# A change to a kernel

A Trainium2 kernel in Tile for eight cores. Each change is traced through the code before it is run; then its result is given, and at the end why.

## The inputs

From the reference program:

~~~python
kernel_name = 'mk_conv_attn_hybrid_d2_conv_nchw384_r2_262ab9'
~~~

The reference program's inputs, by name, type and shape, before any split over the cores:

~~~text
x: bfloat16 [32, 192, 32, 32]
L0_conv_w_qkv: bfloat16 [576, 192]
L0_conv_b_qkv: bfloat16 [576]
L0_conv_temperature: bfloat16 [8, 1, 1]
L0_conv_w_proj: bfloat16 [192, 192]
L0_conv_b_proj: bfloat16 [192]
L1_attn_Wq: bfloat16 [192, 192]
L1_attn_Wk: bfloat16 [192, 192]
L1_attn_Wv: bfloat16 [192, 192]
L1_ffn_W1: bfloat16 [768, 192]
L1_ffn_b1: bfloat16 [768]
L1_ffn_W2: bfloat16 [192, 768]
L1_ffn_b2: bfloat16 [192]
~~~

## The kernel

This version passes the check below.

~~~python
import concourse.bass as bass
import concourse.tile as tile
from concourse import mybir
from concourse.libnrt import PhysicalAddress
from concourse.replica_groups import get_dma_mask_from_physical, logical_to_physical_core_id
BF = mybir.dt.bfloat16
F32 = mybir.dt.float32
AF = mybir.ActivationFunctionType
OP = mybir.AluOpType
AX = mybir.AxisListType
ROUNDS = 4
OUT_DEPTH = 3
N = 1024
SCALE = 192.0 ** -0.5
QB, QEPS = 128.0, 1e-5
def input_shard_spec():
    return {}
def kernel(tc, ins, outs):
    nc = tc.nc
    out = outs[0]
    from contextlib import ExitStack
    with ExitStack() as es:
        const = es.enter_context(tc.sbuf_pool(name="const", bufs=1))
        setup = es.enter_context(tc.sbuf_pool(name="setup", bufs=1))
        psg = es.enter_context(tc.psum_pool(name="psg", bufs=3))
        pss = es.enter_context(tc.psum_pool(name="pss", bufs=2))
        pso = es.enter_context(tc.psum_pool(name="pso", bufs=1))
        def ps_tile(shape, dt=F32):
            return psg.tile(shape, dt, name="ps", tag="ps")
        onesf = const.tile([128, 128], F32, name="onesf")
        nc.vector.memset(onesf[:], 1.0)
        ident = const.tile([128, 128], BF, name="ident")
        identf = const.tile([128, 128], F32, name="identf")
        nc.gpsimd.affine_select(out=identf[:], in_=onesf[:], pattern=[[1, 128]], compare_op=OP.is_equal,
                                fill=0.0, base=0, channel_multiplier=-1)
        nc.vector.tensor_copy(out=ident[:], in_=identf[:])
        temp = ins["L0_conv_temperature"]
        tempb = const.tile([96, 2], BF, name="tempb")
        for hd in range(8):
            nc.gpsimd.dma_start(
                out=tempb[24 * (hd % 4):24 * (hd % 4) + 24, hd // 4:hd // 4 + 1],
                in_=temp[hd, :, :].to_broadcast([24, 1]),
            )
        pid_sp = nc.sync.partition_id()
        pid_pl = nc.gpsimd.partition_id()
        pid_act = nc.scalar.partition_id()
        x = ins["x"]
        xxb = [const.tile([128, 2, N], BF, name=f"xx{j}") for j in range(2)]
        xx = [xxb[j % 2] for j in range(ROUNDS)]
        def load_x(j):
            src = x[bass.ds(pid_sp + 8 * j, 1), :, :, :].rearrange("b (k p) h w -> p (b k) (h w)", p=96)
            nc.sync.dma_start(out=xx[j][0:96, :, :], in_=src)
        load_x(0)
        w_qkv = ins["L0_conv_w_qkv"]
        b_qkv = ins["L0_conv_b_qkv"]
        wnat = setup.tile([96, 4, 192], BF, name="wnat")
        nc.scalar.dma_start(out=wnat[:], in_=w_qkv[0:384, :].rearrange("(m p) c -> p m c", p=96))
        wqkT = const.tile([97, 2, 384], BF, name="wqkT")
        nc.scalar.dma_start(out=wqkT[96:97, 1, :], in_=b_qkv[0:384].unsqueeze(0))
        wv0 = const.tile([96, 2, 194], BF, name="wv0")
        nc.scalar.dma_start(out=wv0[:, :, 0:192], in_=w_qkv[384:576, :].rearrange("(m p) c -> p m c", p=96))
        nc.scalar.dma_start(out=wv0[:, :, 192:193], in_=b_qkv[384:576].rearrange("(m p) -> p m", p=96).unsqueeze(2))
        wpn = setup.tile([96, 2, 192], BF, name="wpn")
        nc.scalar.dma_start(out=wpn[:], in_=ins["L0_conv_w_proj"][:, :].rearrange("(m p) c -> p m c", p=96))
        addI = const.tile([97, 2, 192], F32, name="addI")
        addrow = const.tile([97, 192], BF, name="addrow")
        nc.scalar.dma_start(out=addrow[96:97, :], in_=ins["L0_conv_b_proj"][:].unsqueeze(0))
        wq, wk, wvd = ins["L1_attn_Wq"], ins["L1_attn_Wk"], ins["L1_attn_Wv"]
        wqk = const.tile([128, 2, 384], BF, name="wqk")
        for lo, src in ((0, wq[:, 0:128]), (128, wk[:, 0:128]), (256, wq[:, 128:160]), (288, wk[:, 128:160]),
                        (320, wq[:, 160:192]), (352, wk[:, 160:192])):
            nc.sync.dma_start(out=wqk[0:96, :, lo:lo + src.shape[1]], in_=src.rearrange("(k p) o -> p k o", p=96))
        wvl = const.tile([128, 2, 192], BF, name="wvl")
        nc.sync.dma_start(out=wvl[0:96], in_=wvd[:, :].rearrange("(k p) o -> p k o", p=96))
        w1n = setup.tile([128, 6, 192], BF, name="w1n")
        nc.sync.dma_start(out=w1n[:], in_=ins["L1_ffn_W1"][:, :].rearrange("(m p) c -> p m c", p=128))
        w2n = setup.tile([96, 2, 768], BF, name="w2n")
        nc.sync.dma_start(out=w2n[:], in_=ins["L1_ffn_W2"][:, :].rearrange("(m p) c -> p m c", p=96))
        w1T = const.tile([128, 2, 768], BF, name="w1T")
        nc.gpsimd.memset(w1T[96:128], 0.0)
        nc.sync.dma_start(out=w1T[96:97, 1, :], in_=ins["L1_ffn_b1"][:].unsqueeze(0))
        b2r = const.tile([128, 1, 192], BF, name="b2r")
        nc.sync.dma_start(out=b2r[:, 0, :], in_=ins["L1_ffn_b2"][:].unsqueeze(0).to_broadcast([128, 192]))
        load_x(1)
        for i, eng in ((0, nc.vector), (1, nc.gpsimd)):
            eng.memset(xx[i][96:128].bitcast(F32), 0.0)
            eng.memset(xx[i][96:97, 1, :], 1.0)
        for w in (wqk, wvl):
            nc.vector.memset(w[96:128], 0.0)
        xTb = [const.tile([128, 8, 194], BF, name=f"xTb{i}") for i in range(2)]
        Vb = [const.tile([128, 8, 6, 33], BF, name=f"Vb{i}") for i in range(2)]
        for i in range(2):
            nc.vector.memset(xTb[i][:, :, 192:193], 1.0)
            nc.vector.memset(Vb[i][:, :, :, 32:33], 1.0)
        xT2b = [const.tile([128, 2, N], BF, name=f"xT2b{i}") for i in range(2)]
        for i in range(2):
            nc.gpsimd.memset(xT2b[i][96:128].bitcast(F32), 0.0)
            nc.gpsimd.memset(xT2b[i][96:97, 1, :], 1.0)
        xnT = const.tile([128, 2, N], BF, name="xnT")
        nc.gpsimd.memset(xnT[96:128].bitcast(F32), 0.0)
        MTb = [const.tile([128, 2, 192], BF, name=f"MT{i}") for i in range(2)]
        kzb = [const.tile([128, N], BF, name=f"kz45{i}") for i in range(2)]
        for i in range(2):
            nc.gpsimd.memset(MTb[i][96:128], 0.0)
            for r in (32, 96):
                nc.gpsimd.memset(kzb[i][r:r + 32].bitcast(F32), 0.0)
        hmask = const.tile([128, 2], F32, name="hmask")
        for r in range(4):
            nc.vector.memset(hmask[32 * r:32 * r + 32, r % 2:r % 2 + 1], 1.0)
            nc.vector.memset(hmask[32 * r:32 * r + 32, 1 - r % 2:2 - r % 2], 0.0)
        ones_bf = const.tile([128, 1], BF, name="ones_bf")
        nc.vector.memset(ones_bf[:], 1.0)
        ones_row = const.tile([1, 128], F32, name="ones_row")
        nc.vector.memset(ones_row[:], 1.0)
        mhalf = const.tile([128, 8], F32, name="mhalf")
        nc.vector.memset(mhalf[:], -0.5)
        nc.gpsimd.memset(addI[:], 0.0)
        nc.gpsimd.affine_select(out=addI[0:96, 0, 0:96], in_=onesf[0:96, 0:96], pattern=[[1, 96]],
                                compare_op=OP.is_equal, fill=0.0, base=0, channel_multiplier=-1)
        nc.gpsimd.affine_select(out=addI[0:96, 1, 96:192], in_=onesf[0:96, 0:96], pattern=[[1, 96]],
                                compare_op=OP.is_equal, fill=0.0, base=0, channel_multiplier=-1)
        nc.vector.tensor_copy(out=addI[96:97, 1, :], in_=addrow[96:97, :])
        bmask = const.tile([96, 4, 24], F32, name="bmask")
        nc.gpsimd.memset(bmask[:], 0.0)
        nc.gpsimd.affine_select(out=bmask[:], in_=bmask[:], pattern=[[-24, 4], [0, 24]], compare_op=OP.is_ge,
                                fill=-30000.0, base=0, channel_multiplier=1)
        nc.gpsimd.affine_select(out=bmask[:], in_=bmask[:], pattern=[[24, 4], [0, 24]], compare_op=OP.is_ge,
                                fill=-30000.0, base=23, channel_multiplier=-1)
        for k in range(2):
            pw = ps_tile([96, 384], BF)
            for m in range(4):
                nc.tensor.transpose(pw[:, 96 * m:96 * m + 96], wnat[:, m, 96 * k:96 * k + 96], ident[0:96, 0:96])
            nc.vector.tensor_copy(out=wqkT[0:96, k, :], in_=pw[:])
        wpT = const.tile([96, 2, 192], BF, name="wpT")
        pw = ps_tile([96, 2, 192], BF)
        for k in range(2):
            for m in range(2):
                nc.tensor.transpose(pw[:, k, 96 * m:96 * m + 96], wpn[:, m, 96 * k:96 * k + 96], ident[0:96, 0:96])
        nc.vector.tensor_copy(out=wpT[:], in_=pw[:])
        grp = const.tile([128, 32], F32, name="grp")
        for g in range(6):
            nc.gpsimd.memset(grp[:, 6 * g:min(6 * g + 6, 32)], float(g))
        mygrp = const.tile([128, ROUNDS], F32, name="mygrp")
        vmask = const.tile([128, ROUNDS, 32], F32, name="vmask")
        valid = const.tile([128, ROUNDS], F32, name="valid")
        for j in range(ROUNDS):
            nc.gpsimd.tensor_copy(out=mygrp[:, j:j + 1], in_=grp[:, bass.ds(pid_pl + 8 * j, 1)])
            nc.vector.tensor_scalar(out=vmask[:, j, :], in0=grp[:], scalar1=mygrp[:, j:j + 1], scalar2=None,
                                    op0=OP.is_equal)
        nc.vector.tensor_scalar(out=valid[:], in0=mygrp[:], scalar1=5.0, scalar2=None, op0=OP.is_lt)
        def group_mean(wn, P, M, gs, nm):
            C = wn.shape[2]
            rows = setup.tile([P, M], F32, name=f"rows{nm}")
            nc.vector.tensor_reduce(out=rows[:], in_=wn[:], axis=AX.X, op=OP.add)
            ridx = setup.tile([P, M], F32, name=f"ridx{nm}")
            nc.gpsimd.iota(ridx[:], pattern=[[P, M]], base=0, channel_multiplier=1,
                           allow_small_or_imprecise_dtypes=True)
            ge = setup.tile([P, M, 6], F32, name=f"ge{nm}")
            for g in range(6):
                nc.vector.tensor_scalar(out=ge[:, :, g], in0=ridx[:], scalar1=float(gs * g) - 0.5, scalar2=None,
                                        op0=OP.is_gt)
            ind = setup.tile([P, M, 5], F32, name=f"ind{nm}")
            nc.vector.tensor_sub(out=ind[:], in0=ge[:, :, 0:5], in1=ge[:, :, 1:6])
            ok = setup.tile([P, M], F32, name=f"ok{nm}")
            nc.vector.tensor_scalar(out=ok[:], in0=ge[:, :, 5], scalar1=-1.0, scalar2=1.0, op0=OP.mult, op1=OP.add)
            iT2 = setup.tile([5, M * P], F32, name=f"iT{nm}")
            nc.gpsimd.memset(iT2[:], 1.0)
            nc.gpsimd.affine_select(out=iT2[:], in_=iT2[:], pattern=[[1, M * P]], compare_op=OP.is_ge, fill=0.0,
                                    base=0, channel_multiplier=-gs)
            nc.gpsimd.affine_select(out=iT2[:], in_=iT2[:], pattern=[[-1, M * P]], compare_op=OP.is_ge, fill=0.0,
                                    base=gs - 1, channel_multiplier=gs)
            pg = ps_tile([5, 1])
            for m in range(M):
                nc.tensor.matmul(pg[:], lhsT=ind[:, m, :], rhs=rows[:, m:m + 1], start=(m == 0), stop=(m == M - 1))
            gm = setup.tile([5, 1], F32, name=f"gm{nm}")
            nc.vector.tensor_scalar(out=gm[:], in0=pg[:], scalar1=-1.0 / (gs * C), scalar2=None, op0=OP.mult)
            pm = ps_tile([P, M])
            for m in range(M):
                nc.tensor.matmul(pm[:, m:m + 1], lhsT=iT2[:, P * m:P * m + P], rhs=gm[:], start=True, stop=True)
            nmean = setup.tile([P, M], F32, name=f"nmean{nm}")
            nc.vector.tensor_copy(out=nmean[:], in_=pm[:])
            wb = setup.tile([P, M, C], BF, name=f"wb{nm}")
            for m in range(M):
                nc.scalar.activation(out=wb[:, m, :], in_=wn[:, m, :], func=AF.Sign, bias=nmean[:, m:m + 1],
                                     scale=ok[:, m:m + 1])
            return wb
        w2T = const.tile([128, 6, 192], BF, name="w2T")
        def ffn_weights():
            wb1 = group_mean(w1n, 128, 6, 153, "1")
            for k in range(2):
                pw = ps_tile([96, 768], BF)
                for m in range(6):
                    nc.tensor.transpose(pw[:, 128 * m:128 * m + 128], wb1[:, m, 96 * k:96 * k + 96], ident[:])
                nc.vector.tensor_copy(out=w1T[0:96, k, :], in_=pw[:])
            wb2 = group_mean(w2n, 96, 2, 38, "2")
            for m in range(6):
                pw = ps_tile([128, 192], BF)
                for a in range(2):
                    nc.tensor.transpose(pw[:, 96 * a:96 * a + 96], wb2[:, a, 128 * m:128 * m + 128], ident[0:96, 0:96])
                nc.vector.tensor_copy(out=w2T[:, m, :], in_=pw[:])
        work = es.enter_context(tc.sbuf_pool(name="work", bufs=2, reuse_waits="tile"))
        nbias = const.tile([128, 1], F32, name="nbias")
        nc.vector.memset(nbias[:], 0.0)
        def layernorm(src, dst, lo, n, nm, engs):
            st = work.tile([128, n, 6], F32, name=f"st{nm}")
            mv = work.tile([128, n, 2], F32, name=f"mv{nm}")
            for i in range(n):
                nc.vector.bn_stats(out=st[:, i, :], in_=src[:, lo + i, :])
            for i in range(n):
                nc.vector.bn_aggr(out=mv[:, i, :], in_=st[:, i, :])
            ve = work.tile([128, n], F32, name=f"ve{nm}")
            nc.vector.tensor_scalar(out=ve[:], in0=mv[:, :, 1], scalar1=1e-5, scalar2=None, op0=OP.add)
            rs = work.tile([128, n], F32, name=f"rs{nm}")
            nc.gpsimd.tensor_tensor(out=rs[:], in0=ve[:], in1=mhalf[:, 0:n], op=OP.pow)
            nm_ = work.tile([128, n], F32, name=f"nm{nm}")
            nc.vector.scalar_tensor_tensor(out=nm_[:], in0=mv[:, :, 0], scalar=-1.0, in1=rs[:], op0=OP.mult, op1=OP.mult)
            for i in range(n):
                engs[i % len(engs)].tensor_scalar(out=dst[:, lo + i, :], in0=src[:, lo + i, :], scalar1=rs[:, i:i + 1],
                                        scalar2=nm_[:, i:i + 1], op0=OP.mult, op1=OP.add)
        def l0(j):
            xT = xTb[j % 2]
            for hf in range(2):
                p = ps_tile([128, 4, 256], BF)
                for q in range(4):
                    nt = 4 * hf + q
                    for k in range(2):
                        nc.tensor.transpose(p[:, q, 96 * k:96 * k + 96], xx[j][0:96, k, 128 * nt:128 * nt + 128],
                                            ident[0:96, 0:96])
                nc.vector.tensor_copy(out=xT[:, 4 * hf:4 * hf + 4, 0:192], in_=p[:, :, 0:192])
                yield
            pG = ps_tile([97, 2, 193])
            for a in range(2):
                for nt in range(8):
                    nc.tensor.matmul(pG[:, a, :], lhsT=xT[:, nt, 96 * a:96 * a + 97], rhs=xT[:, nt, 0:193],
                                     start=(nt == 0), stop=(nt == 7))
                yield
            gs = work.tile([97, 2, 194], BF, name="gs", bufs=1)
            nc.vector.tensor_copy(out=gs[:, :, 0:193], in_=pG[:])
            yield
            ts = work.tile([97, 2, 384], BF, name="ts")
            pp = work.tile([97, 2, 384], BF, name="pp", bufs=1)
            for a in range(2):
                pT = ps_tile([97, 384])
                for k in range(2):
                    nc.tensor.matmul(pT[:], lhsT=gs[0:96 + k, k, 96 * a:96 * a + 97], rhs=wqkT[0:96 + k, k, :],
                                     start=(k == 0), stop=(k == 1))
                nc.vector.tensor_copy(out=ts[0:96 + a, a, :], in_=pT[0:96 + a, :])
                nc.vector.tensor_mul(out=pp[0:96 + a, a, :], in0=pT[0:96 + a, :], in1=wqkT[0:96 + a, a, :])
            yield
            psq = ps_tile([96, 4])
            for blk in range(4):
                for k in range(2):
                    nc.tensor.matmul(psq[:, blk:blk + 1], lhsT=pp[0:96 + k, k, 96 * blk:96 * blk + 96],
                                     rhs=ones_bf[0:96 + k, :], start=(k == 0), stop=(k == 1))
            sq = work.tile([96, 4], F32, name="sq")
            nc.vector.tensor_scalar(out=sq[:], in0=psq[:], scalar1=1e-24, scalar2=None, op0=OP.max)
            rn = work.tile([96, 4], F32, name="rn")
            nc.gpsimd.tensor_tensor(out=rn[:], in0=sq[:], in1=mhalf[0:96, 0:4], op=OP.pow)
            rqt = work.tile([96, 2], F32, name="rqt")
            nc.vector.tensor_mul(out=rqt[:], in0=rn[:, 0:2], in1=tempb[:])
            yield
            pS = ps_tile([96, 2, 96])
            for b in range(2):
                for k in range(2):
                    nc.tensor.matmul(pS[:, b, :], lhsT=ts[0:96 + k, k, 192 + 96 * b:288 + 96 * b],
                                     rhs=wqkT[0:96 + k, k, 96 * b:96 * b + 96], start=(k == 0), stop=(k == 1))
            sT = work.tile([96, 2, 96], BF, name="sT")
            for b in range(2):
                nc.vector.tensor_scalar(out=sT[:, b, :], in0=pS[:, b, :], scalar1=rn[:, 2 + b:3 + b], scalar2=None,
                                        op0=OP.mult)
            yield
            pS2 = ps_tile([96, 2, 96], BF)
            for b in range(2):
                nc.tensor.transpose(pS2[:, b, :], sT[:, b, :], ident[0:96, 0:96])
            z = work.tile([96, 2, 96], F32, name="z", bufs=1)
            for b in range(2):
                nc.vector.scalar_tensor_tensor(out=z[:, b, :], in0=pS2[:, b, :], scalar=rqt[:, b:b + 1],
                                               in1=bmask[:].rearrange("p a b -> p (a b)"), op0=OP.mult, op1=OP.add)
            yield
            nm = work.tile([96, 2], F32, name="nmx")
            nc.vector.tensor_reduce(out=nm[:], in_=z[:], axis=AX.X, op=OP.max, negate=True)
            E = work.tile([96, 2, 96], F32, name="E", bufs=1)
            rsum = work.tile([96, 2], F32, name="rsum")
            for b in range(2):
                nc.scalar.activation(out=E[:, b, :], in_=z[:, b, :], func=AF.Exp, bias=nm[:, b:b + 1],
                                     accum_out=rsum[:, b:b + 1])
            rinv = work.tile([96, 2], F32, name="rinv")
            nc.vector.reciprocal(out=rinv[:], in_=rsum[:])
            A = work.tile([96, 2, 96], BF, name="A")
            for b in range(2):
                nc.vector.tensor_scalar(out=A[:, b, :], in0=E[:, b, :], scalar1=rinv[:, b:b + 1], scalar2=None,
                                        op0=OP.mult)
            yield
            pB = ps_tile([96, 2, 192])
            for b in range(2):
                nc.tensor.matmul(pB[:, b, :], lhsT=A[:, b, :], rhs=wpT[:, b, :], start=True, stop=True)
            Bs = work.tile([96, 2, 192], BF, name="Bs")
            nc.vector.tensor_copy(out=Bs[:], in_=pB[:])
            yield
            pM = ps_tile([97, 2, 192])
            for a in range(2):
                for b in range(2):
                    nc.tensor.matmul(pM[:, a, :], lhsT=wv0[:, b, 96 * a:96 * a + 97], rhs=Bs[:, b, :],
                                     start=(b == 0), stop=(b == 1))
            MT = MTb[j % 2]
            nc.vector.tensor_add(out=MT[0:97], in0=pM[:], in1=addI[:])
            yield
            tb = work.tile([128, 8, 192], BF, name="tb")
            xn = work.tile([128, 8, 192], BF, name="xn", bufs=1)
            S[j]["tb"], S[j]["xn"] = tb, xn
            for pr in range(4):
                pt = ps_tile([128, 2, 192])
                for q in range(2):
                    nt = 2 * pr + q
                    for k in range(2):
                        nc.tensor.matmul(pt[:, q, :], lhsT=xx[j][:, k, 128 * nt:128 * nt + 128],
                                         rhs=MT[:, k, :], start=(k == 0), stop=(k == 1))
                nc.vector.tensor_copy(out=tb[:, 2 * pr:2 * pr + 2, :], in_=pt[:])
                yield
                if pr % 2 == 1:
                    layernorm(tb, xn, 2 * pr - 2, 4, "a", [nc.vector, nc.gpsimd])
                    yield
        def transpose_half(src, dst, hf, pairs=False):
            if pairs:
                cols = lambda nt, k: src[:, nt, :].rearrange("t (p k) -> t k p", k=2)[:, k, :]
            else:
                cols = lambda nt, k: src[:, nt, 96 * k:96 * k + 96]
            p = ps_tile([96, 2, 512], BF)
            for q in range(4):
                for k in range(2):
                    nc.tensor.transpose(p[:, k, 128 * q:128 * q + 128], cols(4 * hf + q, k), ident[:])
            nc.vector.tensor_copy(out=dst[0:96, :, 512 * hf:512 * hf + 512], in_=p[:])
        UNITS = {
            0: [[(k, k, 1) for k in range(4)], [(0, 1, 3), (2, 3, 1)], [(1, 2, 2)]],
            1: [[(k, k, 1) for k in range(4, 8)], [(0, 4, 4)], [(1, 4, 4)], [(2, 4, 4)], [(3, 4, 4)],
                [(4, 5, 3), (6, 7, 1)], [(5, 6, 2)]],
        }
        HEADS = ((0, 2), (1, 3), (4, 5))
        def qkv(j):
            qa = work.tile([128, N], BF, name="qa")
            qb = work.tile([128, N], BF, name="qb")
            kz = [work.tile([128, N], BF, name=f"kz{i}") for i in range(2)] + [kzb[j % 2]]
            S[j]["qk"] = (qa, qb, kz)
            V = Vb[j % 2]
            for hf in range(2):
                transpose_half(S[j]["xn"], xnT, hf)
                yield
                c = slice(512 * hf, 512 * hf + 512)
                for blk in range(3):
                    p = ps_tile([128, 512])
                    for k in range(2):
                        nc.tensor.matmul(p[:], lhsT=wqk[:, k, 128 * blk:128 * blk + 128], rhs=xnT[:, k, c],
                                         start=(k == 0), stop=(k == 1))
                    if blk == 0:
                        nc.vector.tensor_copy(out=qa[:, c], in_=p[:])
                    elif blk == 1:
                        nc.vector.tensor_scalar(out=kz[0][:, c], in0=p[:], scalar1=hmask[:, 0:1], scalar2=None,
                                                op0=OP.mult)
                        nc.scalar.activation(out=kz[1][:, c], in_=p[:], func=AF.Copy, scale=hmask[:, 1:2])
                    else:
                        nc.vector.tensor_copy(out=qb[:, c], in_=p[:])
                        for r in (0, 64):
                            nc.vector.tensor_copy(out=kz[2][r:r + 32, c], in_=p[r + 32:r + 64, :])
                    yield
                for pr in range(2):
                    p = ps_tile([128, 2, 192])
                    nt = 4 * hf + 2 * pr
                    for q in range(2):
                        for k in range(2):
                            nc.tensor.matmul(p[:, q, :], lhsT=xnT[:, k, 128 * (nt + q):128 * (nt + q) + 128],
                                             rhs=wvl[:, k, :], start=(k == 0), stop=(k == 1))
                    nc.vector.tensor_copy(out=V[:, nt:nt + 2, :, 0:32],
                                          in_=p[:].rearrange("p a (h d) -> p a h d", h=6))
                    yield
        def attn(j, b):
            qa, qb, kz = S[j]["qk"]
            V, tb = Vb[j % 2], S[j]["tb"]
            if b == 0:
                S[j]["t2"] = work.tile([128, 8, 192], BF, name="t2", bufs=4)
            t2 = S[j]["t2"]
            def pv(pr, where):
                heads = HEADS[pr]
                po = pso.tile([128, 4, 2, 33], F32, name="po")
                for i in range(4):
                    qt = 4 * b + i
                    for hi, h in enumerate(heads):
                        for kt in range(qt + 1):
                            ptile, c = where[kt, qt]
                            nc.tensor.matmul(po[:, i, hi, :], lhsT=ptile[:, hi, c:c + 128], rhs=V[:, kt, h, :],
                                             start=(kt == 0), stop=(kt == qt))
                    yield
                ri = work.tile([128, 4, 2, 1], F32, name="ri")
                nc.vector.reciprocal(out=ri[:], in_=po[:, :, :, 32:33])
                rows = t2[:, 4 * b:4 * b + 4, :]
                if pr < 2:
                    dst = rows[:, :, 0:128].rearrange("p i (h g d) -> p i h g d", h=2, g=2)[:, :, :, pr, :]
                else:
                    dst = rows[:, :, 128:192].rearrange("p i (h d) -> p i h d", h=2)
                nc.vector.tensor_tensor(out=dst, in0=po[:, :, :, 0:32], in1=ri[:].to_broadcast([128, 4, 2, 32]),
                                        op=OP.mult)
                yield
            late = iter(())
            for pr in range(3):
                where = {}
                for u, unit in enumerate(UNITS[b]):
                    s = pss.tile([128, 2, 512], F32, name="s")
                    pt = work.tile([128, 2, 512], BF, name="pt", bufs=10)
                    off = 0
                    for kt, qt, n in unit:
                        for hi in range(2):
                            r, qs, ks = 64 * hi, qb if pr == 2 else qa, kz[pr]
                            nc.tensor.matmul(s[:, hi, off:off + 128 * n], lhsT=ks[r:r + 64, 128 * kt:128 * kt + 128],
                                             rhs=qs[r:r + 64, 128 * qt:128 * (qt + n)], start=True, stop=True,
                                             tile_position=(r, 0))
                        for q in range(n):
                            where[kt, qt + q] = (pt, off + 128 * q)
                        off += 128 * n
                    nc.scalar.activation(out=pt[:, :, 0:off], in_=s[:, :, 0:off], func=AF.Exp, bias=nbias[:],
                                         scale=SCALE)
                    if u == 0:
                        nc.gpsimd.affine_select(out=pt[:], in_=pt[:], pattern=[[0, 8], [1, 128]],
                                                compare_op=OP.is_ge, fill=0.0, base=0, channel_multiplier=-1)
                    next(late, None)
                    yield
                for _ in late:
                    pass
                late = pv(pr, where)
            for _ in late:
                pass
            nc.vector.tensor_add(out=t2[:, 4 * b:4 * b + 4, :], in0=tb[:, 4 * b:4 * b + 4, :],
                                 in1=t2[:, 4 * b:4 * b + 4, :])
            yield
        def absval(dst, src):
            nc.vector.tensor_scalar(out=dst.bitcast(mybir.dt.uint16), in0=src.bitcast(mybir.dt.uint16),
                                    scalar1=0x7FFF, scalar2=None, op0=OP.bitwise_and)
        def absmax(src, P, n, dst):
            am = work.tile([128, 8 * 192], BF, name="amh", bufs=1)
            absval(am[0:P, 0:n].rearrange("p (a b) -> p a b", b=src.shape[-1]), src)
            while n > 512 and n % 2 == 0:
                n //= 2
                nc.vector.tensor_max(out=am[0:P, 0:n], in0=am[0:P, 0:n], in1=am[0:P, n:2 * n])
            nc.vector.tensor_reduce(out=dst, in_=am[0:P, 0:n], axis=AX.X, op=OP.max)
        def core_max(am, P, nm):
            pa = ps_tile([1, P])
            nc.tensor.transpose(pa[:], am[:], identf[0:P, 0:P])
            m1 = work.tile([1, 1], F32, name=f"m1{nm}", bufs=ROUNDS)
            nc.vector.tensor_reduce(out=m1[:], in_=pa[:], axis=AX.X, op=OP.max)
            return m1
        def ffn1(j, hf):
            t2 = S[j]["t2"]
            if hf == 0:
                S[j]["y1"] = work.tile([128, 6, N], BF, name="y1", bufs=3)
                S[j]["am"] = work.tile([128, 12], F32, name="am1")
            y1, am = S[j]["y1"], S[j]["am"]
            xn2 = work.tile([128, 8, 192], BF, name="xn2", bufs=1)
            xnT2 = xT2b[j % 2]
            layernorm(t2, xn2, 4 * hf, 4, "b", [nc.vector])
            yield
            transpose_half(xn2, xnT2, hf)
            yield
            for m in range(6):
                p = ps_tile([128, 512])
                for k in range(2):
                    nc.tensor.matmul(p[:], lhsT=w1T[:, k, 128 * m:128 * m + 128],
                                     rhs=xnT2[:, k, 512 * hf:512 * hf + 512], start=(k == 0), stop=(k == 1))
                nc.scalar.copy(out=y1[:, m, 512 * hf:512 * hf + 512], in_=p[:])
                nc.vector.tensor_reduce(out=am[:, 6 * hf + m:6 * hf + m + 1], in_=p[:], axis=AX.X, op=OP.max,
                                        apply_absolute_value=True)
                yield
            if hf == 1:
                am1 = work.tile([128, 1], F32, name="amr")
                nc.vector.tensor_reduce(out=am1[:], in_=am[:], axis=AX.X, op=OP.max)
                exchange(v1, j, core_max(am1, 128, "1"))
                yield
        v1 = const.tile([1, 32], F32, name="v1")
        v2 = const.tile([1, 32], F32, name="v2")
        recv = [nc.dram_tensor(f"recv{j}", [8, 96, 2 * N], BF) for j in range(ROUNDS)]
        def scale_of(v, j, lo, hi, nm):
            pb = ps_tile([128, 32])
            nc.tensor.matmul(pb[:, lo:hi], lhsT=ones_row[:], rhs=v[:, lo:hi], start=True, stop=True)
            gm = work.tile([128, 32], F32, name=f"gmx{nm}")
            nc.vector.tensor_mul(out=gm[:, lo:hi], in0=pb[:, lo:hi], in1=vmask[:, j, lo:hi])
            g = work.tile([128, 1], F32, name=f"g{nm}")
            nc.vector.tensor_reduce(out=g[:], in_=gm[:, lo:hi], axis=AX.X, op=OP.max)
            d = work.tile([128, 1], F32, name=f"d{nm}")
            nc.vector.tensor_scalar(out=d[:], in0=g[:], scalar1=QEPS, scalar2=1.0 / QB, op0=OP.add, op1=OP.mult)
            dm = work.tile([128, 1], F32, name=f"dm{nm}")
            nc.vector.scalar_tensor_tensor(out=dm[:], in0=g[:], scalar=1.0 / (QB - QEPS), in1=d[:], op0=OP.mult,
                                           op1=OP.max)
            s = work.tile([128, 1], F32, name=f"s{nm}")
            r = work.tile([128, 1], F32, name=f"r{nm}")
            nc.vector.reciprocal(out=r[:], in_=dm[:])
            nc.vector.tensor_mul(out=s[:], in0=r[:], in1=valid[:, j:j + 1])
            return s
        RNG = {0: (0, 16), 1: (8, 24), 2: (8, 24), 3: (24, 32)}
        def ffn2(j):
            yield from ffn2_gelu(j)
            yield from ffn2_mm(j)
        def ffn2_gelu(j):
            y1 = S[j]["y1"]
            s = scale_of(v1, j, *RNG[j], "q")
            yield
            last = j == ROUNDS - 1
            nq = 4 if last else 2
            for q in range(nq):
                c = slice(N // nq * q, N // nq * (q + 1))
                nc.scalar.activation(out=y1[:, :, c], in_=y1[:, :, c], func=AF.Gelu, scale=s[:])
            yield
        def ffn2_mm(j):
            y1 = S[j]["y1"]
            last = j == ROUNDS - 1
            y2 = S[j]["y2"] = work.tile([128, 8, 192], BF, name="y2", bufs=3)
            am3 = work.tile([128, 1], F32, name="am3")
            amq = work.tile([128, 4], F32, name="amq")
            for pr in range(4):
                p = ps_tile([128, 2, 192])
                for q in range(2):
                    nt = 2 * pr + q
                    for m in range(6):
                        nc.tensor.matmul(p[:, q, :], lhsT=y1[:, m, 128 * nt:128 * nt + 128], rhs=w2T[:, m, :],
                                         start=(m == 0), stop=(m == 5))
                    yield
                nc.vector.tensor_tensor(out=y2[:, 2 * pr:2 * pr + 2, :], in0=p[:],
                                        in1=b2r[:].to_broadcast([128, 2, 192]), op=OP.add)
                if last:
                    nc.vector.tensor_reduce(out=amq[:, pr:pr + 1], in_=y2[:, 2 * pr:2 * pr + 2, :], axis=AX.XY,
                                            op=OP.max, apply_absolute_value=True)
            if last:
                nc.vector.tensor_reduce(out=am3[:], in_=amq[:], axis=AX.X, op=OP.max)
            else:
                absmax(y2[:], 128, 8 * 192, am3[:])
            exchange(v2, j, core_max(am3, 128, "2"))
            yield
        def ffn3(j):
            y2, t2 = S[j]["y2"], S[j]["t2"]
            s = scale_of(v2, j, *RNG[j], "z")
            ot = work.tile([128, 8, 192], BF, name="ot", bufs=1)
            o = work.tile([96, 2, N], BF, name="o", bufs=2)
            yield
            for hf in range(2):
                c = slice(4 * hf, 4 * hf + 4)
                nc.vector.scalar_tensor_tensor(out=ot[:, c, :], in0=y2[:, c, :], scalar=s[:], in1=t2[:, c, :],
                                               op0=OP.mult, op1=OP.add)
                transpose_half(ot, o, hf, pairs=True)
                yield
            gather(j, o)
            yield
        def exchange(v, j, sc):
            dst = v[:, 8 * j:8 * j + 8]
            sem = next(sems)
            inc = cc.remote_dma_broadcast_einops(dst, sc[:], remote_sem=sem, repeat="R p c -> S p (R c)")
            cc.wait_inc(sem, inc, acquire=[dst])
        def gather(j, o):
            rv = recv[j]
            sem = next(sems)
            for arm in tc.SwitchCoreId([mybir.EngineType.Pool], n=128):
                rank = arm.logical % 8
                chip = [logical_to_physical_core_id(arm.logical - rank + r, arm.node_id_4) for r in range(8)]
                to = PhysicalAddress.from_phys(chip[0], node_id=arm.node_id_4)
                cc.remote_dma(rv[rank, :, :], o[:].rearrange("p a n -> p (a n)"), remote_sem=sem, pid=to.pnc,
                              routing_id=to.rid, dma_engine_mask=get_dma_mask_from_physical(arm.pa.phys, chip[0]))
                if rank == 0:
                    inc = sum(get_dma_mask_from_physical(c, chip[0]).bit_count() for c in chip)
                    cc.wait_inc(sem, inc, acquire=[rv[:, :, :]])
        def store_all():
            for arm in tc.Switch({mybir.EngineType.SP: pid_sp}, 8):
                if arm == 0:
                    stores = []
                    for j in range(ROUNDS):
                        for q in range(8):
                            d = nc.sync.dma_start(
                                out=out[8 * j + q:8 * j + q + 1, :, :, :].rearrange("r (p k) h w -> (r p) (k h w)", k=2),
                                in_=recv[j][q, :, :])
                            if j < ROUNDS - 1 and len(stores) >= OUT_DEPTH:
                                tc.add_manual_dep(d.ins, stores[-OUT_DEPTH].ins.name, mybir.DependencyInfo(
                                    mybir.DependencyClass.Sync, mybir.DependencyReason.DATA), reason="out stores in turn")
                            stores.append(d)
        S = [dict() for _ in range(ROUNDS)]
        from itertools import chain
        def weave(main, streams):
            debt = [0.0] * len(streams)
            for _ in main:
                for i, (g, r) in enumerate(streams):
                    debt[i] += r
                    while debt[i] >= 1:
                        debt[i] -= 1
                        next(g, None)
            for g, _ in streams:
                for _ in g:
                    pass
        def run(g):
            for _ in g:
                pass
        with tc.collective(replica_groups=[list(range(8))], sems=3 * ROUNDS,
                           shared_outs=[v1[:], v2[:]] + [r[:, :, :] for r in recv]) as cc:
            sems = iter(cc.sems)
            run(l0(0))
            run(qkv(0))
            ffn_weights()
            def part(g, n):
                for _ in range(n):
                    if next(g, 0) == 0:
                        return
                    yield
            def prep(j):
                if j + 1 < ROUNDS:
                    load_x(j + 1)
                    yield from l0(j)
                    yield from qkv(j)
                elif j < ROUNDS:
                    yield from l0(j)
                    yield from qkv(j)
            for j in range(ROUNDS):
                nxt = prep(j + 1)
                if j == 0:
                    first, second = iter(()), ffn1(0, 0)
                elif j == 1:
                    first, second = ffn1(0, 1), ffn1(1, 0)
                elif j == 2:
                    first, second = ffn1(1, 1), chain(ffn2(0), ffn1(2, 0))
                else:
                    mm2 = ffn2_mm(2)
                    first = chain(ffn1(2, 1), ffn2_gelu(1), ffn2_gelu(2), ffn2_mm(1), part(mm2, 6), ffn3(0))
                    second = ffn1(3, 0)
                head = [(first, 3.0 if j == 3 else 1.2)] if j else []
                weave(attn(j, 0), head + [(part(nxt, 11), 1.0)])
                weave(attn(j, 1), [(nxt, 1.2), (second, 0.5 if j < 2 else 1.2 if j == 2 else 2.2)])
            run(ffn1(3, 1))
            run(mm2)
            run(ffn3(1))
            run(ffn3(2))
            run(ffn2(3))
            run(ffn3(3))
            store_all()
~~~

## The check

Each version is built for the chip and then run in the instruction-level simulator with its race detector on. The run must end, and the outputs must be finite and agree with the reference within bounds. A version can fail by a data race, a semaphore race, a deadlock, NaN or inf, wrong values, a read of memory that it has not written, or a refusal by the build. The simulator fills memory that was never written with NaN and refuses most reads of bytes that still belong to an earlier tile. Tile gives a tile its slot at its first write; tiles of one tag take their slots in the order in which the code first writes them, while other ready work may be reordered; a deadlock over slots is found when the kernel is built.

## Change 1, to the kernel above

~~~diff
--- before.py
+++ after.py
@@ -620,15 +620,14 @@
                     first, second = ffn1(1, 1), chain(ffn2(0), ffn1(2, 0))
                 else:
                     mm2 = ffn2_mm(2)
-                    first = chain(ffn1(2, 1), ffn2_gelu(1), ffn2_gelu(2), ffn2_mm(1), part(mm2, 6), ffn3(0))
+                    first = chain(ffn1(2, 1), ffn2_gelu(1), ffn2_gelu(2), ffn2_mm(1), part(mm2, 6), ffn3(0), mm2)
                     second = ffn1(3, 0)
                 head = [(first, 3.0 if j == 3 else 1.2)] if j else []
                 weave(attn(j, 0), head + [(part(nxt, 11), 1.0)])
                 weave(attn(j, 1), [(nxt, 1.2), (second, 0.5 if j < 2 else 1.2 if j == 2 else 2.2)])
             run(ffn1(3, 1))
-            run(mm2)
             run(ffn3(1))
-            run(ffn3(2))
-            run(ffn2(3))
+            run(ffn2_gelu(3))
+            weave(ffn2_mm(3), [(ffn3(2), 0.4)])
             run(ffn3(3))
             store_all()
~~~

### Trace

1. Hunk lines. (a) The `first` chain of j == 3 gains a trailing `mm2`: it touches the tags ps, amh, am3 and m12, v2 columns 16:24, and one of the 12 semaphores. (b) `run(mm2)` goes. (c) `run(ffn3(2))` and `run(ffn2(3))` become `run(ffn2_gelu(3))` and `weave(ffn2_mm(3), [(ffn3(2), 0.4)])`: tags ps, ot, o, y2, sz; v2[24:32]; recv2.

2. Is `mm2` complete without its own run? `ffn2_mm` yields 4*2+1 = 9 times. `part(mm2, 6)` takes six; a yielded None is not 0, so it does not return early. The generator stays referenced by the chain, so the last element resumes at pr=2 after q=1 and gives 3 more. The chain's yields are 9+2+2+9+6+4+3 = 35. `attn(3, 0)` gives 9+1 = 10 trips at rate 3.0, so 30 advances; `for g, _ in streams: for _ in g` drains the other 5. `mm2` is done before `attn(3, 1)`.

3. Does each scale read follow its exchanges? `ffn3(0)` reads v2 0:16: exchanges 0 (in `ffn2(0)` at j=2) and 1 (in `ffn2_mm(1)`) precede it. `ffn3(1)` and `ffn3(2)` read 8:24: exchange 2 now comes at the chain's end, before both. `ffn2_gelu(3)` reads v1 24:32, after `run(ffn1(3, 1))`. `ffn3(3)` reads v2 24:32, after the weave. All bytes have a writer with its `wait_inc`.

4. Can an earlier remote write overwrite a read in progress? A fast core may now send v2 round 2 sooner, into 16:24, while a slow core is in `ffn3(0)` with 0:16. Round 3 lands in 24:32 while `ffn3(2)` reads 8:24. The column ranges of `RNG` are disjoint from these writes. The source `m1` has `bufs=ROUNDS`, so no slot is reused under a send.

5. Semaphores: does the changed order pair them wrongly? The order is now gather 0, v2 round 2, v1 round 3, gather 1, v2 round 3, gather 2, gather 3. Each takes `next(sems)` once; 8 exchanges plus 4 gathers = 12 = `3 * ROUNDS`. All cores trace one program, so the pairing agrees, and no semaphore meets two transfers.

6. The final weave by hand: the main has 9 trips, debt 0.4 each. On trip 3, with pr=1, q=0 written, `ffn3(2)` does scale_of and reaches its first yield. hf 0 comes at trip 5 or 6 by float rounding, and hf 1 at trip 8; 3.6 in all, so `gather(2, o)` is drained after trip 9, where the exchange of v2 round 3 stands. Python rounding is the same on every core.

7. PSUM slots: `ps` has three banks. On trip 3 p(pr=1) is open while pb takes a second slot; pb is read at once by `tensor_mul`. At trip 5/6 and 8 the transpose tile is 2*512*2 = 2048 bytes, one bank, beside one p of 1536 bytes. No tile waits for one later in the order. Does a bank clear break the open group? The Trainium skill's PSUM page limits a `first_mm` clear to its own bank and quadrants; other tiles hold other banks, and each q closes with m==5 before the yield.

8. The held p of `mm2` at pr=2: during `ffn3(0)` it keeps one slot, and pb and two transpose tiles cycle through two others, each read directly by a vector op. The hold now ends sooner than before.

9. SBUF slots: y2 has three; y2(3) takes y2(0)'s, whose last reader is `ffn3(0)`'s `scalar_tensor_tensor`, long issued. y2(2) is a different slot, so `ffn3(2)` reads it safely beside y2(3). ot with one slot: ot(2) waits for ot(1)'s transposes, done in `run(ffn3(1))`. o(2) takes o(0)'s slot and waits for gather 0's send, which every core sends earlier. amh is used by `mm2` only after round 1's reduce. sz holds two, needs two at most.

10. Cross-core cycle? Rank 0's waits on gather 0 or 1 need other cores' sends. Those need only v1 and v2 rounds traced before them: gather 1 needs v2 rounds 1 and 2, both earlier on all cores; the data of gather 2 needs nothing of round 3. No send needs a later wait, so no cycle appears.

11. New operands: none; each instruction is an old one moved. `ffn2_mm(3)` reads y1(3) after `ffn2_gelu(3)`, through y1 dependencies.

12. Forecast: nothing found fails. The riskiest new access is `ffn3(2)`'s v2 read beside the round 3 exchange; `RNG`'s `2: (8, 24)` against `v[:, 8 * j:8 * j + 8]` = 24:32 closes it. A pass is expected.

Verdict before the run: it passes the check (chance of passing: 91 in 100).

### Result

The version passed the check.

## Why change 1 passed

A near version read memory that it had not written, or went out of bounds:

~~~text
concourse.bass_interp.WorkerFailure: Worker process crashed during simulation: 1 (exit code 1), 2 (exit code 1), 3 (exit code 1), 4 (exit code 1), 5 (exit code 1), 6 (exit code 1), 7 (exit code 1), 8 (exit code 1)
Worker 1 raised RuntimeError: Attempt to read data for sbuf tensor v2_268 (id: 48) accessed memory that's partially uninitialized
(The other workers' errors are in this exception's `raised`, and on stderr.)
~~~

From that version to this one:

~~~diff
--- before.py
+++ after.py
@@ -621,5 +621,5 @@
                 else:
                     mm2 = ffn2_mm(2)
-                    first = chain(ffn1(2, 1), ffn2_gelu(1), ffn2_gelu(2), ffn2_mm(1), part(mm2, 6), ffn3(0))
+                    first = chain(ffn1(2, 1), ffn2_gelu(1), ffn2_gelu(2), ffn2_mm(1), part(mm2, 6), ffn3(0), mm2)
                     second = ffn1(3, 0)
                 head = [(first, 3.0 if j == 3 else 1.2)] if j else []
@@ -628,5 +628,4 @@
             run(ffn1(3, 1))
             run(ffn3(1))
-            run(mm2)
             run(ffn2_gelu(3))
             weave(ffn2_mm(3), [(ffn3(2), 0.4)])
~~~

The move is safe only if v2 round 2 is traced before `ffn3(1)`. `scale_of(v2, 1, *RNG[1], "z")` reads columns 8:24 (`1: (8, 24)`), so it needs rounds 1 and 2. Columns 16:24 are written only by `exchange(v2, 2, ...)`, the last act of `mm2`. With `run(mm2)` gone, the line that keeps this right is the trailing `mm2` in `first`. `part(mm2, 6)` leaves the generator suspended after six of nine yields, and the chain supplies the other three. `weave(attn(3, 0), ...)` drains `first`, so the exchange precedes `run(ffn3(1))`.

The near version lacks that trailing `mm2` and has `run(mm2)` after `run(ffn3(1))`. Its `matmul` over `v[:, lo:hi]` was then traced when only 0:16 had a writer. The message fits: v2 "accessed memory that's partially uninitialized", with 8:16 written and 16:24 not. It names the tensor but no instruction; in the code only the `matmul` of `scale_of` reads v2, and in the near version `ffn3(1)` is the only such read traced before all its columns have a writer.

The deciding rule comes from the code and a settled fact. Here `wait_inc` only declares a count, and of the accesses to the `acquire=[dst]` buffer only the later ones wait for it. A read traced earlier does not wait for that count.

The trace in hindsight. Step 3 decided the case: it placed exchange 2 at the chain's end, before `ffn3(1)` and `ffn3(2)`. Step 2 supports it, and its counts hold on recount: 35 chain yields, 30 advances in ten trips, 5 drained. Step 6 left "trip 5 or 6" open; summing 0.4 in floating point puts hf 0 at trip 5, and either order is harmless. Step 12 named `ffn3(2)` beside round 3 as the riskiest access; the near run shows the tighter spot is 16:24 before `ffn3(1)`. The pass settles the slot doubts of steps 7 to 9 and the cycle doubt of step 10 for the build and the simulator; no chip run is shown.

To carry over. When a suspended generator that holds an exchange is moved, list the columns each later `scale_of` reads through `RNG` and check that every round in that range is traced, with its `wait_inc`, before the read.
